# A change to a kernel

A Trainium2 kernel in raw Bass for eight cores. Each change is traced through the code before it is run; then its result is given, and at the end why.

## The inputs

The reference program's inputs, by name, type and shape, before any split over the cores:

~~~text
x: float32 [1, 2048, 256]
ctx_768: float32 [1, 1601, 192]
g_xattn: float32 [1]
g_ffn: float32 [1]
L0_xattn_Wq: float32 [256, 256]
L0_xattn_bq: float32 [256]
L0_xattn_Wk: float32 [192, 256]
L0_xattn_bk: float32 [256]
L0_xattn_Wv: float32 [192, 256]
L0_xattn_bv: float32 [256]
L0_xattn_Wo: float32 [256, 256]
L0_xattn_bo: float32 [256]
L0_ffn_router_W: float32 [2, 256, 6]
L0_ffn_router_b: float32 [2, 6]
L0_ffn_gate_bias: float32 [2, 6]
L0_ffn_exp_Wup: float32 [6, 256, 256]
L0_ffn_exp_bup: float32 [6, 256]
L0_ffn_exp_Wg: float32 [6, 256, 256]
L0_ffn_exp_bg: float32 [6, 256]
L0_ffn_exp_Wdown: float32 [6, 256, 256]
L0_ffn_exp_bdown: float32 [6, 256]
L0_ffn_share_Wup: float32 [256, 512]
L0_ffn_share_bup: float32 [512]
L0_ffn_share_Wg: float32 [256, 256]
L0_ffn_share_bg: float32 [256]
L0_ffn_share_Wdown: float32 [256, 256]
L0_ffn_share_bdown: float32 [256]
L0_ffn_norm_w: float32 [2, 256]
~~~

## The kernel

This version passes the check below. Parts that the changes do not touch are left out, as marked.

~~~python
from contextlib import ExitStack
import numpy as np
import concourse.bass as bass
from concourse import mybir
F32 = mybir.dt.float32
F32R = mybir.dt.float32r
ALU = mybir.AluOpType
ACT = mybir.ActivationFunctionType
AX = mybir.AxisListType
CORES = 8
P = 128
D = 256
C = D // P
NTOK = 2048
TOK = NTOK // CORES
TILES = TOK // P
DC = 192
DR = DC - P
KEYS = 1601
KPAD = KEYS + 1
KB = (KEYS + P - 1) // P
YN_HALF = (range(0, 7), range(7, KB))
SW = KEYS // 4
SB = [(0, SW), (SW, 2 * SW), (2 * SW, 3 * SW), (3 * SW, KPAD)]
TGRP = [range(0, 2), range(2, 6), range(6, 9), range(9, KB)]
NE = 6
ROUNDS = 2
UNITS = 2 + NE
SHARED = (1, 2)
DOWNS = UNITS - 1
DCOUNT = DOWNS - 1 + TILES
SCALE = 1.0 / float(np.sqrt(D // 8))
LN_EPS = 1e-5
RMS_EPS = 1e-6
A, B, E, A_LO = 0, 1, 2, 3
Y, YB, Y_LO, YE = 0, 1, 2, 3
PASSES = ((A, Y), (A_LO, Y), (A, Y_LO), (B, YB), (E, YE))
ONE_HI, ONE_LO = 64, 96
HI, LO = 0, 1
SUM_COL = DC
KW = 2 * P + DR
WQ = 0
WK = WQ + C * D
WV = WK + C * KW
WO = WV + C * D
WA = WO + C * D
WARM = 2 * P
ATT_PARTS = (slice(WQ, WV), slice(WV, WO), slice(WO, WA))
MAT = C * D
WMATS = [3, 4] + [3] * (NE - 1)
WSETS = len(WMATS)
LATE_SETS = (5, 6)
SPLIT_ORDER = [(0, 0), (1, 0), (0, 1), (1, 1), (1, 2), (2, 0), (3, 0), (2, 1), (0, 2), (4, 0), (3, 1), (1, 3),
               (5, 0), (4, 1), (2, 2), (6, 0), (5, 1), (3, 2), (6, 1), (4, 2), (5, 2), (6, 2)]
BEFORE_NORM = 5
BQ = 0
BU = BQ + C
BG = BU + C * UNITS
NCOL = BG + C * UNITS
R_RB = 0
R_GB = R_RB + NE * ROUNDS
R_G = R_GB + NE * ROUNDS
NROW = R_G + 2
W_HI, W_LO, W_HI2 = 0, 32, 64
TWO_HI, TWO_LO = 31, 96
LN_BANKS, Q_BANKS, Z_BANKS, VO_BANK = (0, 3), (1, 2), (0, 3, 1), 6
SCORE = ((4, 5, 6, 7), (0, 1, 2, 3))
SCORE_ORDER = [(0, 0), (1, 0), (0, 1), (1, 1), (0, 2), (0, 3), (1, 2), (1, 3)]
U_BANK, UT_BANK, OUT_BANK = (4, 7), 5, (6, 4)
H_BANKS, G_BANKS, D_BANKS, R_BANK = (0, 1, 2), (3, 4), (5, 6), 7
XS_BANKS = (D_BANKS[0], G_BANKS[1])
WARM_START, WARM_GAP, WARM_NORM = 22, 3, 16
def weight_set(k):
    return k if k < SHARED[1] else k - 1
def up_mat(k):
    return 1 if k == SHARED[1] else 0
def gate_mat(k):
    return 2 if k in SHARED else 1
def down_mat(k):
    return 3 if k in SHARED else 2
def down_index(r, k):
    return DOWNS * r + (0 if k == 0 else k - 1)
def expert(k):
    return 0 if k == 0 else k - len(SHARED)
def late_unit(k):
    return 0 if k == 3 else k - 2
def wait(eng, sem, value):
    if value > 0:
        eng.wait_ge(sem, value)
def build(nc, x, ctxT, ctx, w_att, b_o, w_ffn, cols, rows, w_router, b_down, norm_rows, out):
    with ExitStack() as stack:
        place = [(nc.sbuf_base + 31) // 32 * 32]
        def at(name, shape, dt, offset):
            return nc.alloc_sbuf_tensor_at(name, shape, dt, offset=offset)
        def sb(name, shape, dt=F32):
            size = 4 * int(np.prod(shape[1:]))
            t = at(name, shape, dt, place[0])
            place[0] += (size + 31) // 32 * 32
            return t
        def sem(name):
            return stack.enter_context(nc.semaphore(name))
        colp = sb("colp", [P, NCOL])
# ... lines 103 to 131 left out
        rt_eq = sb("rt_eq", [P, TILES, NE, NE])
        rt_s = sb("rt_s", [P, TILES])
        rt_w = sb("rt_w", [P, TILES, NE])
        rt_n = sb("rt_n", [P, TILES, NE])
        rt_wf = sb("rt_wf", [P, TILES, NE])
        x_in = sb("x_in", [P, TILES, D])
        u_low = at("u_low", [P, TILES, D], F32, place[0])
        x2 = sb("x2", [P, TILES, D])
        state = sb("state", [P, TILES, D])
        wa = sb("wa", [P, WA])
        bo_rows = sb("bo_rows", [P, C * D])
        wvo_hi = sb("wvo_hi", [P, C, D], F32R)
        wvo_lo = sb("wvo_lo", [P, C, D], F32R)
        yn_raw = at("yn_raw", [P, KB, 2, DC], F32, place[0])
        yn = sb("yn", [P, KB, 2, DC], F32R)
        u32 = at("u32", [P, TILES, D], F32, place[0])
        ln_xn = sb("ln_xn", [P, TILES, D])
        xn_t = sb("xn_t", [P, C, TOK])
        q32 = sb("q32", [P, C, TOK])
        zt = sb("zt", [P, 4, TOK], F32R)
        uT_hi = sb("uT_hi", [P, TILES, C, P], F32R)
        uT_lo = sb("uT_lo", [P, TILES, C, P], F32R)
        xT_hi = sb("xT_hi", [P, C, TOK], F32R)
        xT_lo = sb("xT_lo", [P, C, TOK], F32R)
        w_hi, w_lo, w_raw = {}, {}, {}
        def place_set(s):
            w_hi[s] = sb(f"w_hi{s}", [P, WMATS[s] * MAT], F32R)
            w_raw[s] = at(f"w_raw{s}", [P, WMATS[s] * MAT], F32, place[0])
            w_lo[s] = sb(f"w_lo{s}", [P, WMATS[s] * MAT], F32R)
        for s in range(WSETS):
            if s not in LATE_SETS:
                place_set(s)
        shared = place[0]
        yk = sb("yk", [P, 4, KPAD], F32R)
        end = place[0]
        place[0] = shared
        for s in LATE_SETS:
# ... lines 169 to 189 left out
        ps = stack.enter_context(nc.psum_tensor("ps", [P, 8, 512], F32))
        def router_part(first, square=False):
            n = TILES * NE * (NE if square else 1)
            part = ps[:, R_BANK, TOK + first:TOK + first + n]
            if square:
                return part.rearrange("p (t a b) -> p t a b", t=TILES, a=NE)
            return part.rearrange("p (t a) -> p t a", t=TILES)
        g_ps, b_ps = (router_part(TILES * NE * i) for i in range(2))
        gt_ps, eq_ps = (router_part(TILES * NE * (2 + NE * i), True) for i in range(2))
        c_ps = router_part(TILES * NE * (2 + 2 * NE))
        ld_cols, ld_rows, ld_norm, ld_bo, ld_small = (sem(n) for n in (
            "ld_cols", "ld_rows", "ld_norm", "ld_bo", "ld_small"))
        ld_x = sem("ld_x")
        ld_wa = [sem(f"ld_wa{n}") for n in range(len(ATT_PARTS))]
        ld_y = [sem(f"ld_y{b}") for b in range(len(SB))]
        ld_yn = [sem(f"ld_yn{h}") for h in range(2)]
        ld_w = [[sem(f"ld_w{s}_{m}") for m in range(WMATS[s])] for s in range(WSETS)]
        out_done = sem("out_done")
        zeroed, ident_done, warm_done, pads_done, tri_done, half_done, one_rows, twos, small_hi, small_lo = (sem(n) for n in (
            "zeroed", "ident_done", "warm_done", "pads_done", "tri_done", "half_done", "one_rows", "twos", "small_hi", "small_lo"))
        y_lo, ye_lo, yn_split_hi, yn_split_lo = (sem(n) for n in ("y_lo", "ye_lo", "yn_split_hi", "yn_split_lo"))
        y_hi = [sem(f"y_hi{b}") for b in range(len(SB))]
        w_split_hi = [sem(f"w_split_hi{s}") for s in range(WSETS)]
        w_split_lo = [sem(f"w_split_lo{s}") for s in range(WSETS)]
        tanh_done = sem("tanh_done")
        ln_st, ln_ag, ln_var, ln_rs, ln_done, lnT_mm, lnT_act, lnT_dve = (sem(n) for n in (
            "ln_st", "ln_ag", "ln_var", "ln_rs", "ln_done", "lnT_mm", "lnT_act", "lnT_dve"))
        q_mm, q_act, q_dve, z_mm, z_act, z_dve = (sem(n) for n in ("q_mm", "q_act", "q_dve", "z_mm", "z_act", "z_dve"))
        wvo_mm, wvo_sum, wvo_act, wvo_dve = (sem(n) for n in ("wvo_mm", "wvo_sum", "wvo_act", "wvo_dve"))
        s_mm, s_max, s_max4, s_neg, s_exp = (sem(n) for n in ("s_mm", "s_max", "s_max4", "s_neg", "s_exp"))
        t_mm, t_act, t_dve = (sem(n) for n in ("t_mm", "t_act", "t_dve"))
        sum_done, inv_done, gate_done, u_part, u_mm, u_dve, uT_mm, uT_act, uT_dve, o_mm, o_x2, x2_kept = (sem(n) for n in (
            "sum_done", "inv_done", "gate_done", "u_part", "u_mm", "u_dve", "uT_mm", "uT_act", "uT_dve", "o_mm", "o_x2", "x2_kept"))
        xT_mm, xs_act, xs_dve = (sem(n) for n in ("xT_mm", "xs_act", "xs_dve"))
        h_mm, h_act, h_dve, g_mm, g_act, a_mul, a_sum, a_act, a_dve, a_pool, d_mm = (sem(n) for n in (
            "h_mm", "h_act", "h_dve", "g_mm", "g_act", "a_mul", "a_sum", "a_act", "a_dve", "a_pool", "d_mm"))
        y_dve = [sem(f"y_dve{t}") for t in range(TILES)]
        r_mm, r_chain, r_tanh, r_sig, r_ready, wT_mm, wT_act = (sem(n) for n in (
            "r_mm", "r_chain", "r_tanh", "r_sig", "r_ready", "wT_mm", "wT_act"))
        eps_done, sq_act, ms_pool, y_norm, e_w, f_dve = (sem(n) for n in (
            "eps_done", "sq_act", "ms_pool", "y_norm", "e_w", "f_dve"))
        def f(ap):
            return ap.bitcast(F32)
        def mat(m):
            return slice(m * MAT, m * MAT + MAT)
        def raw_block(b):
            lo, hi = SB[b]
            return y_raw[:, 2 * lo:2 * hi].rearrange("p (h n) -> p h n", h=2)
        def yn_half(v, h):
            return v[:, YN_HALF[h][0]:YN_HALF[h][-1] + 1, :]
        def attended(t):
            return ps[:, OUT_BANK[t], TOK:TOK + D]
        def turned(t):
            return ps[:, XS_BANKS[t], 0:D].rearrange("p (c n) -> p c n", c=C)
        def activations(r, k):
            if k == UNITS - 1:
                return aa
            bank = G_BANKS[(UNITS * r + k) % 2]
            return ps[:, bank, 0:C * TOK].rearrange("p (c n) -> p c n", c=C)
        def down_place(r, k, t):
            if k == UNITS - 1:
                return (H_BANKS[(UNITS * r + k - 1) % 3], G_BANKS[0])[t], 0
            return D_BANKS[down_index(r, k) % 2], t * D
        block = stack.enter_context(nc.Block())
        @block.sync
        def _(sp):
            sp.dma_start(x_in[:], x.rearrange("(p t) d -> p t d", t=TILES)).then_inc(ld_x, 16)
            def attention_weights(n):
                sp.dma_start(wa[:, ATT_PARTS[n]], w_att[:, ATT_PARTS[n]]).then_inc(ld_wa[n], 16)
            def context_block(b):
                lo, hi = SB[b]
                sp.dma_start(y_raw[:, 2 * lo:2 * hi], ctxT[:, 2 * lo:2 * hi]).then_inc(ld_y[b], 16)
            attention_weights(0)
            sp.dma_start(colp[:], cols).then_inc(ld_cols, 16)
            context_block(0)
            context_block(1)
# ... lines 266 to 274 left out
            def weights(s, m):
                first = (sum(WMATS[:s]) + m) * MAT
                sp.dma_start(w_raw[s][:, mat(m)], w_ffn[:, first:first + MAT]).then_inc(ld_w[s][m], 16)
            for s, m in SPLIT_ORDER[:2]:
                weights(s, m)
# ... lines 280 to 295 left out
        def _(pool):
# ... lines 297 to 305 left out
            pool.wait_ge(pads_done, TILES)
            nc.gpsimd.memset(f(yk[DR:P, YE, :]), 1.0).then_inc(one_rows, 1)
            pool.wait_ge(one_rows, 1)
            pool.wait_ge(half_done, 1)
            def ln_root(n, t):
                pool.wait_ge(ln_var, TILES * n + t + 1)
                nc.gpsimd.tensor_tensor(rstd[:, n, t:t + 1], var[:, n, t:t + 1], half[:], ALU.pow).then_inc(ln_rs, 1)
# ... lines 313 to 325 left out
            for column in (TWO_HI, TWO_LO):
                nc.gpsimd.memset(wp[:, :, column:column + 1], 2.0).then_inc(twos, 1)
            pool.wait_ge(ye_lo, len(SB))
            for h in range(2):
                pool.wait_ge(yn_split_hi, h + 1)
                nc.gpsimd.tensor_tensor(yn_half(yn[:, :, LO, :], h), yn_half(yn_raw[:, :, LO, :], h), f(yn_half(yn[:, :, HI, :], h)),
                                        ALU.subtract).then_inc(yn_split_lo, 1)
            pool.wait_ge(ld_small, 96)
            by_half = wr[:].rearrange("p u c h e -> p h (u c) e")
# ... lines 335 to 338 left out
            nc.gpsimd.tensor_tensor(by_half[:, 1], raw, f(wr[:]).rearrange("p u c h e -> p h (u c) e")[:, 0],
                                    ALU.subtract).then_inc(small_lo, 1)
            pool.wait_ge(small_lo, 1)
            nc.gpsimd.tensor_copy(bd[0:W_HI2, :], f(bd_hi[0:W_HI2, :])).then_inc(small_lo, 1)
            pool.wait_ge(small_lo, 2)
            nc.gpsimd.tensor_tensor(bd[W_HI2:P, :], bd_raw[W_HI2:P, :], f(bd_hi[W_HI2:P, :]), ALU.subtract).then_inc(small_lo, 1)
            pool.wait_ge(small_lo, 3)
            def set_low(s, m):
                pool.wait_ge(w_split_hi[s], m + 1)
                nc.gpsimd.tensor_tensor(w_lo[s][:, mat(m)], w_raw[s][:, mat(m)], f(w_hi[s][:, mat(m)]),
                                        ALU.subtract).then_inc(w_split_lo[s], 1)
            for s, m in SPLIT_ORDER[:BEFORE_NORM]:
                set_low(s, m)
# ... lines 352 to 357 left out
            def norm_root(r, t):
                pool.wait_ge(sq_act, TILES * r + t + 1)
                nc.gpsimd.tensor_tensor(root[:, t:t + 1], sums[:, t:t + 1], half[:], ALU.pow).then_inc(ms_pool, 1)
            for r in range(ROUNDS):
                m = down_index(r, UNITS - 1)
                pool.wait_ge(a_act, C * m + 1)
                nc.gpsimd.tensor_tensor(a_lo[:, m % 3, 0], aa[:, 0], f(a_hi[:, m % 3, 0]), ALU.subtract).then_inc(a_pool, 1)
                for t in range(TILES):
                    if r:
                        pool.wait_ge(y_norm, t + 1)
                    norm_root(r, t)
        @block.scalar
        def _(act):
            def context_high(b):
                lo, hi = SB[b]
                act.wait_ge(ld_y[b], 16)
                nc.scalar.copy(yk[:, Y:YB + 1, lo:hi], raw_block(b)).then_inc(y_hi[b], 1)
            def rows_high(h):
                act.wait_ge(ld_yn[h], 16)
                nc.scalar.copy(yn_half(yn[:, :, HI, :], h), yn_half(yn_raw[:, :, LO, :], h)).then_inc(yn_split_hi, 1)
            def set_high(s, m):
                act.wait_ge(ld_w[s][m], 16)
                nc.scalar.copy(w_hi[s][:, mat(m)], w_raw[s][:, mat(m)]).then_inc(w_split_hi[s], 1)
            act.wait_ge(lnT_mm, 1)
            nc.scalar.copy(xn_t[:, 0, :], ps[:, LN_BANKS[0], 0:TOK]).then_inc(lnT_act, 1)
            act.wait_ge(ld_cols, 16)
            act.wait_ge(q_mm, 1)
            nc.scalar.activation(q32[:, 0, :], ps[:, Q_BANKS[0], 0:TOK], ACT.Identity, bias=colp[:, BQ:BQ + 1]).then_inc(q_act, 1)
            def keys_high(part):
                act.wait_ge(z_mm, part + 1)
                nc.scalar.copy(zt[:, part, :], ps[:, Z_BANKS[part], 0:TOK]).then_inc(z_act, 1)
            keys_high(A)
            keys_high(B)
            keys_high(E)
            context_high(2)
            context_high(3)
            rows_high(0)
            def exponent(t):
                act.wait_ge(s_neg, t + 1)
                first = SCORE[t][0]
                nc.scalar.activation(prob[t][:, 0:3 * SW].rearrange("p (b n) -> p b n", b=3), ps[:, first:first + 3, 0:SW],
                                     ACT.Exp, bias=negm[:, t:t + 1], scale=SCALE,
                                     accum_out=rsum[:, t:t + 1]).then_inc(s_exp, 1)
                nc.scalar.activation(prob[t][:, 3 * SW:KEYS], ps[:, first + 3, 0:KEYS - 3 * SW], ACT.Exp,
                                     bias=negm[:, t:t + 1], scale=SCALE,
                                     accum_out=rsum2[:, t:t + 1]).then_inc(s_exp, 1)
            def probs_high(t, i):
                n, k0 = len(TGRP[i]) * P, TGRP[i][0] * P
                act.wait_ge(t_mm, 4 * t + i + 1)
                nc.scalar.copy(pT_hi[t][:, k0:k0 + n], ps[:, SCORE[t][i], 0:n]).then_inc(t_act, 1)
            def values_high(t):
                act.wait_ge(uT_mm, t + 1)
                nc.scalar.copy(uT_hi[:, t], ps[:, UT_BANK, t * D:t * D + D].rearrange("p (c n) -> p c n", c=C)).then_inc(uT_act, 1)
            def sets_high(first, end):
                for s, m in SPLIT_ORDER[first:end]:
                    set_high(s, m)
# ... lines 414 to 417 left out
            exponent(1)
            act.wait_ge(ld_rows, 16)
            nc.scalar.activation(tanh_g[:], rowp[:, R_G:R_G + 2], ACT.Tanh).then_inc(tanh_done, 1)
            sets_high(0, 1)
# ... lines 422 to 425 left out
            probs_high(1, 3)
            act.wait_ge(wvo_sum, 1)
            nc.scalar.copy(wvo_hi[:], ps[:, VO_BANK, :].rearrange("p (c n) -> p c n", c=C)).then_inc(wvo_act, 1)
            sets_high(1, 3)
            act.wait_ge(half_done, 1)
            nc.scalar.activation(warm[:], half[:], ACT.Silu)
            sets_high(3, 5)
            values_high(1)
            sets_high(5, 11)
            def input_high(r, t):
                act.wait_ge(xT_mm, TILES * r + t + 1)
                nc.scalar.copy(xT_hi[:, :, t * P:t * P + P], turned(t)).then_inc(xs_act, 1)
            def keep_attended(t):
                act.wait_ge(xs_dve, TILES)
                nc.scalar.copy(x2[:, t, :], attended(t)).then_inc(x2_kept, 1)
            def after_up(r, k):
                n = UNITS * r + k
                wait(act, g_mm, n - 1)
                act.wait_ge(h_mm, n + 1)
                for c in range(C):
                    nc.scalar.activation(h_hi[:, n % 2, c, :], ps[:, H_BANKS[n % 3], c * TOK:c * TOK + TOK], ACT.Identity,
                                         bias=colp[:, BU + C * k + c:BU + C * k + c + 1]).then_inc(h_act, 1)
            def after_gate(r, k):
                n = UNITS * r + k
                wait(act, a_mul, C * (n - 1))
                act.wait_ge(g_mm, n + 1)
                for c in range(C):
                    nc.scalar.activation(sg[:, n % 2, c, :], ps[:, G_BANKS[n % 2], c * TOK:c * TOK + TOK], ACT.Silu,
                                         bias=colp[:, BG + C * k + c:BG + C * k + c + 1]).then_inc(g_act, 1)
            def activated_high(r, k):
                n, m = UNITS * r + k, down_index(r, k)
                if m >= 3:
                    round_, unit = divmod(m - 3, DOWNS)
                    act.wait_ge(d_mm, DCOUNT * round_ + unit + 1 + (TILES - 1 if unit == DOWNS - 1 else 0))
                if k == UNITS - 1:
                    for c in range(C):
                        act.wait_ge(a_mul, C * n + c + 1)
                        nc.scalar.copy(a_hi[:, m % 3, c], aa[:, c]).then_inc(a_act, 1)
                else:
                    if k == SHARED[1]:
                        act.wait_ge(a_sum, r + 1)
                    else:
                        act.wait_ge(a_mul, C * n + C)
                    nc.scalar.copy(a_hi[:, m % 3], activations(r, k)).then_inc(a_act, C)
            def squares(r, t):
                act.wait_ge(eps_done, 1)
                act.wait_ge(y_dve[t], DOWNS * (r + 1))
                nc.scalar.activation(sq[:, t, :], acc[:, t, :], ACT.Square, scale=1.0 / float(np.sqrt(D)), accum_out=sums[:, t:t + 1]).then_inc(sq_act, 1)
            LATER = [14, 15, 17, 18, 19, 20, 21, 22, 22]
            for r in range(ROUNDS):
# ... lines 476 to 484 left out
                for k in range(UNITS):
                    if k == 4:
                        act.wait_ge(wT_mm, r + 1)
                        nc.scalar.copy(wT[:], ps[:, R_BANK, 0:TOK]).then_inc(wT_act, 1)
                    if k < UNITS - 1:
                        after_up(r, k + 1)
# ... lines 491 to 493 left out
                    if k == 1:
                        act.wait_ge(r_sig, r + 1)
                        nc.scalar.activation(rt_w[:], rt_w[:], ACT.Tanh, scale=0.5).then_inc(r_tanh, 1)
                    if k == 3:
# ... lines 498 to 505 left out
        def _(dve):
            nc.vector.memset(f(warm_rows[:]), 1.0).then_inc(warm_done, 1)
            for t in range(TILES):
                if t == 0:
                    dve.wait_ge(ld_x, 16)
                nc.vector.bn_stats(bn6[:, 0, t, :], x_in[:, t, :]).then_inc(ln_st, 1)
                dve.wait_ge(ln_st, t + 1)
                nc.vector.bn_aggr(mv[:, 0, t, :], bn6[:, 0, t, :]).then_inc(ln_ag, 1)
                dve.wait_ge(ln_ag, t + 1)
                nc.vector.tensor_scalar(var[:, 0, t:t + 1], mv[:, 0, t, 1:2], LN_EPS, None, ALU.add).then_inc(ln_var, 1)
            def context_low_a(b):
                lo, hi = SB[b]
                dve.wait_ge(y_hi[b], 1)
                nc.vector.tensor_tensor(yk[:, Y_LO, lo:hi], raw_block(b)[:, 0], f(yk[:, Y, lo:hi]), ALU.subtract).then_inc(y_lo, 1)
            def context_low_b(b):
                lo, hi = SB[b]
                nc.vector.tensor_tensor(yk[0:DR, YE, lo:hi], raw_block(b)[0:DR, 1], f(yk[0:DR, YB, lo:hi]),
                                        ALU.subtract).then_inc(ye_lo, 1)
            for t in range(TILES):
                dve.wait_ge(ln_rs, t + 1)
                nc.vector.tensor_scalar(ln_xn[:, t, :], x_in[:, t, :], mv[:, 0, t, 0:1], rstd[:, 0, t:t + 1],
                                        ALU.subtract, ALU.mult).then_inc(ln_done, 1)
            dve.wait_ge(lnT_mm, C)
            nc.vector.tensor_copy(xn_t[:, 1, :], ps[:, LN_BANKS[1], 0:TOK]).then_inc(lnT_dve, 1)
            dve.wait_ge(ld_cols, 16)
            dve.wait_ge(q_mm, C)
            nc.vector.tensor_scalar(q32[:, 1, :], ps[:, Q_BANKS[1], 0:TOK], colp[:, BQ + 1:BQ + 2], None, ALU.add).then_inc(q_dve, 1)
            def keys_low(part, rows_, column):
                dve.wait_ge(z_act, part + 1)
                nc.vector.tensor_tensor(zt[rows_, column, :], ps[rows_, Z_BANKS[part], 0:TOK], f(zt[rows_, part, :]),
                                        ALU.subtract).then_inc(z_dve, 1)
            context_low_a(0)
            dve.wait_ge(one_rows, 1)
            context_low_b(0)
            keys_low(A, slice(0, P), A_LO)
            keys_low(B, slice(DR, P), B)
            keys_low(E, slice(ONE_LO, ONE_LO + 1), E)
            for b in (1, 2, 3):
                context_low_a(b)
                context_low_b(b)
            def bank_max(t, b):
                lo, hi = SB[b]
                dve.wait_ge(s_mm, SCORE_ORDER.index((t, b)) + 1)
                nc.vector.tensor_reduce(bmax[:, t, b:b + 1], ps[:, SCORE[t][b], 0:min(hi, KEYS) - lo], AX.X,
                                        ALU.max).then_inc(s_max, 1)
            def neg_max(t):
                dve.wait_ge(s_max, len(SB) * (t + 1))
                nc.vector.tensor_reduce(rmax[:, t:t + 1], bmax[:, t, :], AX.X, ALU.max).then_inc(s_max4, 1)
                dve.wait_ge(s_max4, t + 1)
                nc.vector.tensor_scalar(negm[:, t:t + 1], rmax[:, t:t + 1], -SCALE, None, ALU.mult).then_inc(s_neg, 1)
            def probs_low(t, i):
                n, k0 = len(TGRP[i]) * P, TGRP[i][0] * P
                dve.wait_ge(t_act, 4 * t + i + 1)
                nc.vector.tensor_tensor(pT_lo[t][:, k0:k0 + n], ps[:, SCORE[t][i], 0:n], f(pT_hi[t][:, k0:k0 + n]),
                                        ALU.subtract).then_inc(t_dve, 1)
            def weight_sum(t):
                return u32[:, t, SUM_COL:SUM_COL + 1]
            def total(t):
                one = slice(t, t + 1)
                dve.wait_ge(s_exp, 2 * t + 2)
                if t == 0:
                    dve.wait_ge(zeroed, 6)
                nc.vector.tensor_scalar(weight_sum(t), rsum[:, one], rsum2[:, one], None, ALU.add).then_inc(sum_done, 1)
            def inverse(t):
                one = slice(t, t + 1)
                dve.wait_ge(sum_done, t + 1)
                nc.vector.reciprocal(rinv[:, one], weight_sum(t)).then_inc(inv_done, 1)
                dve.wait_ge(inv_done, t + 1)
                if t == 0:
                    dve.wait_ge(tanh_done, 1)
                nc.vector.tensor_scalar(scale_out[:, one], rinv[:, one], tanh_g[:, 0:1], None, ALU.mult).then_inc(gate_done, 1)
            def values(t):
                dve.wait_ge(u_mm, t + 1)
                nc.vector.tensor_copy(u_low[:, t, 0:DC], ps[:, U_BANK[t], DC:2 * DC]).then_inc(u_part, 1)
                dve.wait_ge(u_part, t + 1)
                nc.vector.tensor_tensor(u32[:, t, 0:DC], ps[:, U_BANK[t], 0:DC], u_low[:, t, 0:DC], ALU.add).then_inc(u_dve, 1)
            def values_low(t):
                dve.wait_ge(uT_act, t + 1)
                nc.vector.tensor_tensor(uT_lo[:, t], ps[:, UT_BANK, t * D:t * D + D].rearrange("p (c n) -> p c n", c=C),
                                        f(uT_hi[:, t]), ALU.subtract).then_inc(uT_dve, 1)
            def residual(t):
                dve.wait_ge(o_mm, t + 1)
                dve.wait_ge(gate_done, t + 1)
                nc.vector.scalar_tensor_tensor(out=attended(t), in0=attended(t), scalar=scale_out[:, t:t + 1],
                                               in1=x_in[:, t, :], op0=ALU.mult, op1=ALU.add).then_inc(o_x2, 1)
                dve.wait_ge(o_x2, t + 1)
                nc.vector.bn_stats(bn6[:, 1, t, :], attended(t)).then_inc(ln_st, 1)
            def variance(t):
                dve.wait_ge(ln_st, TILES + t + 1)
                nc.vector.bn_aggr(mv[:, 1, t, :], bn6[:, 1, t, :]).then_inc(ln_ag, 1)
                dve.wait_ge(ln_ag, TILES + t + 1)
                nc.vector.tensor_scalar(var[:, 1, t:t + 1], mv[:, 1, t, 1:2], LN_EPS, None, ALU.add).then_inc(ln_var, 1)
            def normed(t):
                dve.wait_ge(ln_rs, TILES + t + 1)
                nc.vector.tensor_scalar(state[:, t, :], attended(t), mv[:, 1, t, 0:1], rstd[:, 1, t:t + 1],
                                        ALU.subtract, ALU.mult).then_inc(ln_done, 1)
            for t in range(TILES):
                for b in range(len(SB)):
# ... lines 604 to 615 left out
            dve.wait_ge(ld_bo, 16)
            nc.vector.tensor_tensor(ps[:, VO_BANK, :], ps[:, VO_BANK, :], bo_rows[:], ALU.add).then_inc(wvo_sum, 1)
            probs_low(1, 2)
            probs_low(1, 3)
            inverse(0)
            dve.wait_ge(wvo_act, 1)
            nc.vector.tensor_tensor(wvo_lo[:], ps[:, VO_BANK, :].rearrange("p (c n) -> p c n", c=C), f(wvo_hi[:]),
                                    ALU.subtract).then_inc(wvo_dve, 1)
            total(1)
            inverse(1)
# ... lines 626 to 633 left out
            def input_low(r, t):
                dve.wait_ge(xs_act, TILES * r + t + 1)
                nc.vector.tensor_tensor(xT_lo[:, :, t * P:t * P + P], turned(t), f(xT_hi[:, :, t * P:t * P + P]),
                                        ALU.subtract).then_inc(xs_dve, 1)
            def h_low(r, k):
                n = UNITS * r + k
                dve.wait_ge(h_act, C * n + C)
                for c in range(C):
                    nc.vector.scalar_tensor_tensor(out=h_lo[:, n % 2, c, :], in0=ps[:, H_BANKS[n % 3], c * TOK:c * TOK + TOK],
                                                   scalar=colp[:, BU + C * k + c:BU + C * k + c + 1],
                                                   in1=f(h_hi[:, n % 2, c, :]), op0=ALU.add, op1=ALU.subtract).then_inc(h_dve, 1)
            def activated(r, k):
                n, m = UNITS * r + k, down_index(r, k)
                if k == UNITS - 1:
                    wait(dve, a_pool, r)
                for c in range(C):
                    dve.wait_ge(g_act, C * n + (c + 1 if k in (SHARED[0], UNITS - 1) else C))
                    dst = as0[:, c, :] if k == SHARED[0] else activations(r, k)[:, c, :]
                    nc.vector.scalar_tensor_tensor(out=dst, in0=ps[:, H_BANKS[n % 3], c * TOK:c * TOK + TOK],
                                                   scalar=colp[:, BU + C * k + c:BU + C * k + c + 1],
                                                   in1=sg[:, n % 2, c, :], op0=ALU.add, op1=ALU.mult).then_inc(a_mul, 1)
            def shared_sum(r):
                dve.wait_ge(a_mul, C * (UNITS * r + SHARED[1]) + C)
                nc.vector.tensor_tensor(activations(r, SHARED[1]), activations(r, SHARED[1]), as0[:], ALU.add).then_inc(a_sum, 1)
            def activated_low(r, k):
                m = down_index(r, k)
                chunks = slice(1, C) if k == UNITS - 1 else slice(0, C)
                dve.wait_ge(a_act, C * m + C)
                nc.vector.tensor_tensor(a_lo[:, m % 3, chunks], activations(r, k)[:, chunks], f(a_hi[:, m % 3, chunks]),
                                        ALU.subtract).then_inc(a_dve, C)
            CHAIN = 13
            def link(instruction, r, step):
                instruction.then_inc(r_chain, 1)
                dve.wait_ge(r_chain, CHAIN * r + step)
            def selected(r):
                def per_tile(first):
                    return rowp[:, first + r * NE:first + r * NE + NE].unsqueeze(1).broadcast_to([P, TILES, NE])
# ... lines 671 to 676 left out
                link(nc.vector.tensor_tensor(g_ps, gates[:, :, NE:2 * NE], rt_g[:], ALU.add), r, 2)
                nc.vector.tensor_tensor(b_ps, g_ps, per_tile(R_GB), ALU.add).then_inc(r_chain, 1)
                link(nc.vector.tensor_tensor(rt_b[:], g_ps, per_tile(R_GB), ALU.add), r, 4)
                mine = b_ps.unsqueeze(3).broadcast_to([P, TILES, NE, NE])
# ... lines 681 to 684 left out
            def gate_difference(r):
                link(nc.vector.tensor_tensor(rt_eq[:], gt_ps, rt_eq[:], ALU.add), r, 8)
                link(nc.vector.tensor_reduce(rt_n[:], rt_eq[:], AX.X, ALU.add), r, 9)
                link(nc.vector.scalar_tensor_tensor(out=rt_w[:], in0=rt_n[:], scalar=2.0, in1=g_ps,
                                                    op0=ALU.is_lt, op1=ALU.mult), r, 10)
                link(nc.vector.tensor_reduce(rt_s[:], rt_w[:], AX.X, ALU.add), r, 11)
                nc.vector.scalar_tensor_tensor(out=rt_w[:], in0=g_ps, scalar=2.0,
                                               in1=rt_s[:].unsqueeze(2).broadcast_to([P, TILES, NE]),
                                               op0=ALU.mult, op1=ALU.subtract).then_inc(r_sig, 1)
                nc.vector.tensor_scalar(c_ps, rt_n[:], 2.0, 0.5, ALU.is_lt, ALU.mult).then_inc(r_chain, 1)
            def route(r):
# ... lines 696 to 699 left out
                nc.vector.scalar_tensor_tensor(out=rt_wf[:], in0=rt_w[:], scalar=1.0, in1=c_ps,
                                               op0=ALU.add, op1=ALU.mult).then_inc(r_chain, 1)
                dve.wait_ge(r_chain, CHAIN * r + CHAIN)
                if r == 0:
# ... lines 704 to 706 left out
                dve.wait_ge(r_ready, 2 * r + 1)
                nc.vector.tensor_tensor(wp[:, :, W_LO:W_LO + NE], rt_wf[:], wp[:, :, W_HI:W_HI + NE], ALU.subtract).then_inc(r_ready, 1)
            def accumulate(r, k, tiles=range(TILES)):
                m = down_index(r, k)
                if k == 0:
                    dve.wait_ge(ln_done if r == 0 else y_norm, 2 * TILES if r == 0 else TILES * r)
                    dve.wait_ge(r_chain, CHAIN * r + CHAIN)
                for t in tiles:
# ... lines 715 to 723 left out
                    if k == SHARED[1]:
                        nc.vector.tensor_tensor(acc[:, t, 0:D], part, acc[:, t, 0:D], ALU.add).then_inc(y_dve[t], 1)
                    else:
                        nc.vector.scalar_tensor_tensor(out=acc[:, t, 0:D], in0=part, scalar=rt_wf[:, t, expert(k):expert(k) + 1],
                                                       in1=before[:, t, 0:D], op0=ALU.mult, op1=ALU.add).then_inc(y_dve[t], 1)
            for r in range(ROUNDS):
                for t in range(TILES):
# ... lines 731 to 768 left out
            for t in range(TILES):
                dve.wait_ge(ms_pool, TILES * last + t + 1)
                dve.wait_ge(e_w, t + 1)
                nc.vector.scalar_tensor_tensor(out=x2[:, t, :], in0=state[:, t, :], scalar=root[:, t:t + 1], in1=x2[:, t, :],
                                               op0=ALU.mult, op1=ALU.add).then_inc(f_dve, 1)
        @block.tensor
        def _(pe):
            def passes(dst, pairs, start=False, stop=False):
                for i, (left, right) in enumerate(pairs):
                    last = nc.tensor.matmul(dst, left, right, start=(start and i == 0), stop=(stop and i == len(pairs) - 1))
                return last
            def with_moving_high(terms):
                return [pair for wh, wl, vh, vl in terms for pair in ((wh, vh), (wl, vh))]
            def with_moving_low(terms):
                return [(wh, vl) for wh, wl, vh, vl in terms]
            def with_stationary_high(terms):
                return [pair for wh, wl, vh, vl in terms for pair in ((wh, vh), (wh, vl))]
            def with_stationary_low(terms):
                return [(wl, vh) for wh, wl, vh, vl in terms]
            def keep_warm(n, bank):
                for _ in range(n):
                    nc.tensor.matmul(ps[:, bank, 0:WARM], warm_rows[:, 0:P], warm_rows[:], start=True, stop=True)
            pe.wait_ge(warm_done, 1)
            keep_warm(WARM_START, SCORE[0][3])
            pe.wait_ge(ident_done, 1)
            pe.wait_ge(ln_done, TILES)
            for t in range(TILES):
                for c in range(C):
                    m = nc.tensor.transpose(ps[:, LN_BANKS[c], t * P:t * P + P], ln_xn[:, t, c * P:c * P + P], ident[:])
                    if t == TILES - 1:
                        m.then_inc(lnT_mm, 1)
            keep_warm(WARM_GAP, SCORE[0][3])
            pe.wait_ge(ld_wa[0], 16)
            for e in range(C):
                for c in range(C):
                    if e == 0:
                        pe.wait_ge(lnT_act if c == 0 else lnT_dve, 1)
                    start = WQ + c * D + e * P
                    m = nc.tensor.matmul(ps[:, Q_BANKS[e], 0:TOK], wa[:, start:start + P], xn_t[:, c, :],
                                         start=(c == 0), stop=(c == C - 1))
                m.then_inc(q_mm, 1)
            keep_warm(WARM_GAP, SCORE[0][3])
            for part in (A, B, E):
                for c in range(C):
                    pe.wait_ge(q_act if c == 0 else q_dve, 1)
                    start = WK + c * KW + {A: 0, B: P, E: P + DR}[part]
                    m = nc.tensor.matmul(ps[:, Z_BANKS[part], 0:TOK], wa[:, start:start + P], q32[:, c, :],
                                         start=(c == 0), stop=(c == C - 1))
                m.then_inc(z_mm, 1)
            def value_weights():
                pe.wait_ge(ld_wa[1], 16)
                pe.wait_ge(ld_wa[2], 16)
                pe.wait_ge(t_dve, 4)
                for j in range(C):
                    for c in range(C):
                        start = WV + c * D + j * P
                        m = nc.tensor.matmul(ps[:, VO_BANK, j * D:j * D + D], wa[:, start:start + P], wa[:, WO + c * D:WO + c * D + D],
                                             start=(c == 0), stop=(c == C - 1))
                m.then_inc(wvo_mm, 1)
            def scores(t, b, which):
                lo, hi = SB[b]
                for n in which:
                    left, right = PASSES[n]
                    if t == 0:
                        if b == 0 and n == 0:
                            pe.wait_ge(z_act, 1)
                        if b == 0 and left in (A_LO, B, E):
                            pe.wait_ge(z_dve, {A_LO: 1, B: 2, E: 3}[left])
                        if n == 0:
                            pe.wait_ge(y_hi[b], 1)
# ... lines 839 to 855 left out
            def prob_transposes(t):
                pe.wait_ge(pads_done, TILES)
                for i, group in enumerate(TGRP):
                    pe.wait_ge(s_exp, 2 * t + (1 if (group[-1] + 1) * P <= 3 * SW else 2))
                    for n, kb in enumerate(group):
                        m = nc.tensor.transpose(ps[:, SCORE[t][i], n * P:n * P + P], prob[t][:, kb * P:kb * P + P], ident[:])
                    m.then_inc(t_mm, 1)
# ... lines 863 to 879 left out
            def value_transposes(t):
                pe.wait_ge(u_dve, t + 1)
                if t == 0:
                    pe.wait_ge(t_dve, 2)
                for c in range(C):
                    m = nc.tensor.transpose(ps[:, UT_BANK, t * D + c * P:t * D + c * P + P], u32[:, t, c * P:c * P + P], ident[:])
                m.then_inc(uT_mm, 1)
            def attention_out(t):
                pe.wait_ge(uT_act, t + 1)
                if t == 0:
                    pe.wait_ge(wvo_dve, 1)
                    pe.wait_ge(t_dve, 3)
                terms = [(uT_hi[:, t, c, :], uT_lo[:, t, c, :], wvo_hi[:, c, :], wvo_lo[:, c, :]) for c in range(C)]
                passes(attended(t), with_stationary_high(terms), start=True)
                pe.wait_ge(uT_dve, t + 1)
                passes(attended(t), with_stationary_low(terms), stop=True).then_inc(o_mm, 1)
            def input_transposes(r, t):
                if r == 0:
                    pe.wait_ge(ln_done, TILES + t + 1)
                    pe.wait_ge(t_dve, 4 * t + 4)
                else:
                    pe.wait_ge(y_norm, TILES * (r - 1) + t + 1)
                for c in range(C):
                    m = nc.tensor.transpose(ps[:, XS_BANKS[t], c * P:c * P + P], state[:, t, c * P:c * P + P], ident[:])
                m.then_inc(xT_mm, 1)
# ... lines 905 to 920 left out
            def w(s, m, c, e):
                start = (m * C + c) * D + e * P
                return w_hi[s][:, start:start + P], w_lo[s][:, start:start + P]
# ... lines 924 to 988 left out
            def gates(t):
                return ps[:, R_BANK, t * P:t * P + 2 * NE]
            def gates_of_high(r, t):
                pe.wait_ge(xs_act, TILES * r + t + 1)
                if r == 0:
                    pe.wait_ge(small_lo, 1)
                else:
                    pe.wait_ge(wT_act, r)
                for c in range(C):
                    nc.tensor.matmul(gates(t), xT_hi[:, c, t * P:t * P + P], wr[:, r, c, :, :].rearrange("p h e -> p (h e)"),
                                     start=(c == 0), stop=False)
            def gates_of_low(r, t):
                pe.wait_ge(xs_dve, TILES * r + t + 1)
                for c in range(C):
                    m = nc.tensor.matmul(gates(t)[:, 0:NE], xT_lo[:, c, t * P:t * P + P], wr[:, r, c, HI, :],
                                         start=False, stop=(c == C - 1))
                m.then_inc(r_mm, 1)
            def router_weights(r):
                pe.wait_ge(r_ready, 2 * (r + 1))
                for t in range(TILES):
                    m = nc.tensor.transpose(ps[:, R_BANK, t * P:t * P + P], wp[:, t, :], ident[:])
                m.then_inc(wT_mm, 1)
# ... lines 1011 to 1030 left out
def kernel(**inputs):
# ... lines 1032 to 1034 left out
    def rows_by_partition(w):
        k = w.shape[0] // P
        return w.reshape(k, P, w.shape[1]).transpose(1, 0, 2).reshape(P, k * w.shape[1])
    def columns(v):
        return v.reshape(-1, C, P).transpose(2, 0, 1).reshape(P, -1)
    y = a["ctx_768"][0]
    yT = np.zeros((DC, KPAD), y.dtype)
    yT[:, :KEYS] = y.T
    ctxT = np.stack([yT[:P], np.concatenate([yT[P:], yT[P:]])], axis=1)
    ctxT = np.concatenate([ctxT[:, :, lo:hi].reshape(P, -1) for lo, hi in SB], axis=1)
    ctx = np.zeros((KB * P, DC), y.dtype)
    ctx[:KEYS] = y
    ctx = ctx.reshape(KB, P, DC).transpose(1, 0, 2)
    wk, bk = a["L0_xattn_Wk"].T, a["L0_xattn_bk"]
    keys = np.zeros((D, KW), wk.dtype)
    keys[:, :DC], keys[:, DC:DC + DR], keys[:, DC + ONE_HI], keys[:, DC + ONE_LO] = wk, wk[:, P:], bk, bk
    wv = np.zeros((D, D), wk.dtype)
    wv[:, :DC], wv[:, SUM_COL] = a["L0_xattn_Wv"].T, a["L0_xattn_bv"]
    w_att = np.concatenate([rows_by_partition(w) for w in (
        a["L0_xattn_Wq"], keys, wv, a["L0_xattn_Wo"])], axis=1)
    experts = [[a["L0_ffn_exp_Wup"][e], a["L0_ffn_exp_Wg"][e], a["L0_ffn_exp_Wdown"][e]] for e in range(NE)]
    shared = [a["L0_ffn_share_Wup"][:, 0:D], a["L0_ffn_share_Wup"][:, D:2 * D], a["L0_ffn_share_Wg"], a["L0_ffn_share_Wdown"]]
    ws = sum([experts[0], shared] + experts[1:], [])
    w_ffn = np.concatenate([rows_by_partition(m) for m in ws], axis=1)
    sbg = a["L0_ffn_share_bg"]
    bup, bg = a["L0_ffn_exp_bup"], a["L0_ffn_exp_bg"]
    cols = np.concatenate([columns(v) for v in (
        a["L0_xattn_bq"], bup[:1], a["L0_ffn_share_bup"], bup[1:], bg[:1], sbg, sbg, bg[1:])], axis=1)
    rows = np.concatenate([a["L0_ffn_router_b"].reshape(-1), a["L0_ffn_gate_bias"].reshape(-1), a["g_xattn"], a["g_ffn"]])[None, :]
    w_router = a["L0_ffn_router_W"].reshape(ROUNDS, C, P, NE).transpose(2, 0, 1, 3).reshape(P, -1)
    repeated = {"ctxT": ctxT, "ctx": ctx, "w_att": w_att, "b_o": a["L0_xattn_bo"][None, :], "w_ffn": w_ffn, "cols": cols,
                "rows": rows, "w_router": w_router,
                "b_down": np.concatenate([a["L0_ffn_exp_bdown"], a["L0_ffn_share_bdown"][None]]),
                "norm_rows": a["L0_ffn_norm_w"].reshape(1, -1)}
    assert w_att.shape == (P, WA) and cols.shape == (P, NCOL) and rows.shape == (1, NROW)
    repeated = {k: np.ascontiguousarray(v) for k, v in repeated.items()}
    x = a["x"][0]
    in_maps = [{"x": np.ascontiguousarray(x[i * TOK:(i + 1) * TOK]), **repeated} for i in range(CORES)]
    nc = bacc.Bacc("TRN2", target_bir_lowering=False, num_devices=CORES)
    args = [nc.dram_tensor(k, v.shape, mybir.dt.from_np(v.dtype), kind="ExternalInput").ap() for k, v in in_maps[0].items()]
    o = nc.dram_tensor("out", (TOK, D), F32, kind="ExternalOutput").ap()
# ... lines 1076 to 1079 left out
~~~

## The check

Each version is built for the chip and then run in the instruction-level simulator with its race detector on. The run must end, and the outputs must be finite and agree with the reference within bounds. A version can fail by a data race, a semaphore race, a deadlock, NaN or inf, wrong values, a read of memory that it has not written, or a refusal by the build. The simulator fills memory that was never written with NaN and refuses most reads of bytes that still belong to an earlier tile.

## Change 1, to the kernel above

~~~diff
--- before.py
+++ after.py
@@ -63,13 +63,13 @@
 NROW = R_G + 2
 W_HI, W_LO, W_HI2 = 0, 32, 64
 TWO_HI, TWO_LO = 31, 96
-LN_BANKS, Q_BANKS, Z_BANKS, VO_BANK = (0, 3), (1, 2), (0, 3, 1), 6
+LN_BANKS, QK_BANKS, Z_BANKS, ZB_BANK, VO_BANK = (0, 3), (1, 2), (0, 3, 1), 4, 6
 SCORE = ((4, 5, 6, 7), (0, 1, 2, 3))
 SCORE_ORDER = [(0, 0), (1, 0), (0, 1), (1, 1), (0, 2), (0, 3), (1, 2), (1, 3)]
 U_BANK, UT_BANK, OUT_BANK = (4, 7), 5, (6, 4)
 H_BANKS, G_BANKS, D_BANKS, R_BANK = (0, 1, 2), (3, 4), (5, 6), 7
 XS_BANKS = (D_BANKS[0], G_BANKS[1])
-WARM_START, WARM_GAP, WARM_NORM = 22, 3, 16
+WARM_START, WARM_GAP, WARM_NORM = 17, 3, 16
 def weight_set(k):
     return k if k < SHARED[1] else k - 1
 def up_mat(k):
@@ -147,7 +147,8 @@
         u32 = at("u32", [P, TILES, D], F32, place[0])
         ln_xn = sb("ln_xn", [P, TILES, D])
         xn_t = sb("xn_t", [P, C, TOK])
-        q32 = sb("q32", [P, C, TOK])
+        wqk = sb("wqk", [P, C, KW])
+        zb = sb("zb", [P, 3])
         zt = sb("zt", [P, 4, TOK], F32R)
         uT_hi = sb("uT_hi", [P, TILES, C, P], F32R)
         uT_lo = sb("uT_lo", [P, TILES, C, P], F32R)
@@ -214,7 +215,8 @@
         tanh_done = sem("tanh_done")
         ln_st, ln_ag, ln_var, ln_rs, ln_done, lnT_mm, lnT_act, lnT_dve = (sem(n) for n in (
             "ln_st", "ln_ag", "ln_var", "ln_rs", "ln_done", "lnT_mm", "lnT_act", "lnT_dve"))
-        q_mm, q_act, q_dve, z_mm, z_act, z_dve = (sem(n) for n in ("q_mm", "q_act", "q_dve", "z_mm", "z_act", "z_dve"))
+        qk_mm, qk_act, qk_dve, zb_mm, zb_dve, z_mm, z_act, z_dve = (sem(n) for n in (
+            "qk_mm", "qk_act", "qk_dve", "zb_mm", "zb_dve", "z_mm", "z_act", "z_dve"))
         wvo_mm, wvo_sum, wvo_act, wvo_dve = (sem(n) for n in ("wvo_mm", "wvo_sum", "wvo_act", "wvo_dve"))
         s_mm, s_max, s_max4, s_neg, s_exp = (sem(n) for n in ("s_mm", "s_max", "s_max4", "s_neg", "s_exp"))
         t_mm, t_act, t_dve = (sem(n) for n in ("t_mm", "t_act", "t_dve"))
@@ -378,14 +380,15 @@
             def set_high(s, m):
                 act.wait_ge(ld_w[s][m], 16)
                 nc.scalar.copy(w_hi[s][:, mat(m)], w_raw[s][:, mat(m)]).then_inc(w_split_hi[s], 1)
+            act.wait_ge(qk_mm, 1)
+            nc.scalar.copy(wqk[:, 0, :], ps[:, QK_BANKS[0], 0:KW]).then_inc(qk_act, 1)
             act.wait_ge(lnT_mm, 1)
             nc.scalar.copy(xn_t[:, 0, :], ps[:, LN_BANKS[0], 0:TOK]).then_inc(lnT_act, 1)
-            act.wait_ge(ld_cols, 16)
-            act.wait_ge(q_mm, 1)
-            nc.scalar.activation(q32[:, 0, :], ps[:, Q_BANKS[0], 0:TOK], ACT.Identity, bias=colp[:, BQ:BQ + 1]).then_inc(q_act, 1)
             def keys_high(part):
+                act.wait_ge(zb_dve, part + 1)
                 act.wait_ge(z_mm, part + 1)
-                nc.scalar.copy(zt[:, part, :], ps[:, Z_BANKS[part], 0:TOK]).then_inc(z_act, 1)
+                nc.scalar.activation(zt[:, part, :], ps[:, Z_BANKS[part], 0:TOK], ACT.Identity,
+                                     bias=zb[:, part:part + 1]).then_inc(z_act, 1)
             keys_high(A)
             keys_high(B)
             keys_high(E)
@@ -525,15 +528,18 @@
                 dve.wait_ge(ln_rs, t + 1)
                 nc.vector.tensor_scalar(ln_xn[:, t, :], x_in[:, t, :], mv[:, 0, t, 0:1], rstd[:, 0, t:t + 1],
                                         ALU.subtract, ALU.mult).then_inc(ln_done, 1)
+            dve.wait_ge(qk_mm, C)
+            nc.vector.tensor_copy(wqk[:, 1, :], ps[:, QK_BANKS[1], 0:KW]).then_inc(qk_dve, 1)
             dve.wait_ge(lnT_mm, C)
             nc.vector.tensor_copy(xn_t[:, 1, :], ps[:, LN_BANKS[1], 0:TOK]).then_inc(lnT_dve, 1)
-            dve.wait_ge(ld_cols, 16)
-            dve.wait_ge(q_mm, C)
-            nc.vector.tensor_scalar(q32[:, 1, :], ps[:, Q_BANKS[1], 0:TOK], colp[:, BQ + 1:BQ + 2], None, ALU.add).then_inc(q_dve, 1)
+            for part in (A, B, E):
+                dve.wait_ge(zb_mm, part + 1)
+                nc.vector.tensor_copy(zb[:, part:part + 1], ps[:, ZB_BANK, part:part + 1]).then_inc(zb_dve, 1)
             def keys_low(part, rows_, column):
                 dve.wait_ge(z_act, part + 1)
-                nc.vector.tensor_tensor(zt[rows_, column, :], ps[rows_, Z_BANKS[part], 0:TOK], f(zt[rows_, part, :]),
-                                        ALU.subtract).then_inc(z_dve, 1)
+                nc.vector.scalar_tensor_tensor(out=zt[rows_, column, :], in0=ps[rows_, Z_BANKS[part], 0:TOK],
+                                               scalar=zb[rows_, part:part + 1], in1=f(zt[rows_, part, :]),
+                                               op0=ALU.add, op1=ALU.subtract).then_inc(z_dve, 1)
             context_low_a(0)
             dve.wait_ge(one_rows, 1)
             context_low_b(0)
@@ -790,6 +796,21 @@
                     nc.tensor.matmul(ps[:, bank, 0:WARM], warm_rows[:, 0:P], warm_rows[:], start=True, stop=True)
             pe.wait_ge(warm_done, 1)
             keep_warm(WARM_START, SCORE[0][3])
+            def key_columns(part):
+                return WK + {A: 0, B: P, E: P + DR}[part]
+            def query_bias(part):
+                for c in range(C):
+                    first = key_columns(part) + c * KW
+                    m = nc.tensor.matmul(ps[:, ZB_BANK, part:part + 1], wa[:, first:first + P], colp[:, BQ + c:BQ + c + 1],
+                                         start=(c == 0), stop=(c == C - 1))
+                m.then_inc(zb_mm, 1)
+            pe.wait_ge(ld_wa[0], 16)
+            for e in range(C):
+                for c in range(C):
+                    first = WQ + c * D + e * P
+                    m = nc.tensor.matmul(ps[:, QK_BANKS[e], 0:KW], wa[:, first:first + P], wa[:, WK + c * KW:WK + c * KW + KW],
+                                         start=(c == 0), stop=(c == C - 1))
+                m.then_inc(qk_mm, 1)
             pe.wait_ge(ident_done, 1)
             pe.wait_ge(ln_done, TILES)
             for t in range(TILES):
@@ -797,24 +818,20 @@
                     m = nc.tensor.transpose(ps[:, LN_BANKS[c], t * P:t * P + P], ln_xn[:, t, c * P:c * P + P], ident[:])
                     if t == TILES - 1:
                         m.then_inc(lnT_mm, 1)
-            keep_warm(WARM_GAP, SCORE[0][3])
-            pe.wait_ge(ld_wa[0], 16)
-            for e in range(C):
-                for c in range(C):
-                    if e == 0:
+            pe.wait_ge(ld_cols, 16)
+            query_bias(A)
+            keep_warm(2, SCORE[0][3])
+            for part in (A, B, E):
+                for c in range(C):
+                    if part == A:
+                        pe.wait_ge(qk_act if c == 0 else qk_dve, 1)
                         pe.wait_ge(lnT_act if c == 0 else lnT_dve, 1)
-                    start = WQ + c * D + e * P
-                    m = nc.tensor.matmul(ps[:, Q_BANKS[e], 0:TOK], wa[:, start:start + P], xn_t[:, c, :],
-                                         start=(c == 0), stop=(c == C - 1))
-                m.then_inc(q_mm, 1)
-            keep_warm(WARM_GAP, SCORE[0][3])
-            for part in (A, B, E):
-                for c in range(C):
-                    pe.wait_ge(q_act if c == 0 else q_dve, 1)
-                    start = WK + c * KW + {A: 0, B: P, E: P + DR}[part]
-                    m = nc.tensor.matmul(ps[:, Z_BANKS[part], 0:TOK], wa[:, start:start + P], q32[:, c, :],
+                    first = key_columns(part) - WK
+                    m = nc.tensor.matmul(ps[:, Z_BANKS[part], 0:TOK], wqk[:, c, first:first + P], xn_t[:, c, :],
                                          start=(c == 0), stop=(c == C - 1))
                 m.then_inc(z_mm, 1)
+                if part != A:
+                    query_bias(part)
             def value_weights():
                 pe.wait_ge(ld_wa[1], 16)
                 pe.wait_ge(ld_wa[2], 16)
@@ -1051,7 +1068,7 @@
     wv = np.zeros((D, D), wk.dtype)
     wv[:, :DC], wv[:, SUM_COL] = a["L0_xattn_Wv"].T, a["L0_xattn_bv"]
     w_att = np.concatenate([rows_by_partition(w) for w in (
-        a["L0_xattn_Wq"], keys, wv, a["L0_xattn_Wo"])], axis=1)
+        a["L0_xattn_Wq"].T, keys, wv, a["L0_xattn_Wo"])], axis=1)
     experts = [[a["L0_ffn_exp_Wup"][e], a["L0_ffn_exp_Wg"][e], a["L0_ffn_exp_Wdown"][e]] for e in range(NE)]
     shared = [a["L0_ffn_share_Wup"][:, 0:D], a["L0_ffn_share_Wup"][:, D:2 * D], a["L0_ffn_share_Wg"], a["L0_ffn_share_Wdown"]]
     ws = sum([experts[0], shared] + experts[1:], [])
~~~

### Trace

1. The diff in order.
 - Constants: `Q_BANKS` becomes `QK_BANKS = (1, 2)`, new `ZB_BANK = 4`, `WARM_START` 22 to 17.
 - SBUF: `q32` (2048 B per partition) is replaced by `wqk` (2·320·4 = 2560 B) and `zb` (12 B, padded to 32).
 - Semaphores: the `q_*` three go; `qk_mm, qk_act, qk_dve, zb_mm, zb_dve` come.
 - ACT: copies bank 1 to `wqk[:, 0]` before the `xn_t` copy; `ld_cols` wait removed; `keys_high` waits on `zb_dve` and adds a bias.
 - DVE: copies bank 2 to `wqk[:, 1]`; `ld_cols` wait removed; three copies from bank 4 to `zb`; `keys_low` becomes an add and subtract.
 - PE: product of Wq and K into banks 1 and 2, `query_bias` into bank 4 columns 0 to 2, z from `wqk` and `xn_t`.
 - Host: Wq is transposed.

2. Is the algebra kept? Old: q_j = sum_i Wq[i,j] x_i + bq_j, then z = K^T q. New: `wa[:, WQ + c*D + e*P]` holds Wq.T rows j in chunk c and columns i in chunk e. With K as moving operand, bank e becomes (Wq K)[i chunk e, 0:320]. Then z = (Wq K)^T x plus K^T bq. `query_bias` sums over c of K[j chunk c, part columns] against `colp[:, BQ + c]`, which is K^T bq. Equal.

3. Do the indices fit? `key_columns(part) - WK` gives 0, 128 and 192; the last slice ends at 320 = KW. KW of 320 fp32 is 1280 B, inside one bank. `ld_wa[0]` covers `ATT_PARTS[0]` = WQ to WV, so both Wq and K have landed. Closed.

4. Are removed waits missed? ACT later reads `colp` as bias in `after_up`; DVE reads it in `h_low`. PE waits `ld_cols` 16 before `query_bias(A)`; DVE waits `zb_mm` 1, which follows it; ACT waits `zb_dve` 1. The chain covers both engines by `nc.vector.tensor_copy(zb[:, part:part + 1], ...)`. `colp` in PE's own matmul is covered directly.

5. Is there a cycle? PE's `qk_mm` needs only `ld_wa[0]`. DVE reaches `wait_ge(qk_mm, C)` after `ln_done` is 2, so PE's `ln_done` wait is satisfiable. PE's transposes give `lnT_mm` 2, and ACT and DVE then give `lnT_act` and `lnT_dve`. PE raises `zb_mm` 1, 2, 3 with no wait on `zb_dve`; DVE raises `zb_dve` to 3; ACT follows with `z_act` 1, 2, 3; `keys_low` comes after all three copies. No cycle.

6. Are the reused banks 0, 1 and 3 safe? z for A writes bank 0 after `lnT_act`. z for B writes bank 3 after `lnT_dve`, already waited for in A's c = 1. z for E writes bank 1 after `qk_act`. ACT has finished reading each. Closed.

7. Operand legality: `keys_low` has one PSUM tensor input; `zb` and `zt` in SBUF start on the same partition (0, 64 or 96). `zb` is visible to DVE because `z_act` part + 1 follows `zb_dve` part + 1. The ACT bias comes from SBUF. The matmul with one fp32 column is within a bank. All legal.

8. Bank 4: who orders PE and DVE there? PE sequence:
 - `query_bias(A)` writes column 0, `zb_mm` = 1.
 - Warm matmuls go to `SCORE[0][3]` = bank 7. z(A) waits on `qk_act`, `qk_dve`, `lnT_act` and `lnT_dve`.
 - z(B), then `query_bias(B)` writes column 1, `zb_mm` = 2.
 - z(E), then `query_bias(E)` writes column 2, `zb_mm` = 3.
 
 DVE sequence: the `xn_t` copy raises `lnT_dve`, and only then does it wait `zb_mm` 1 and read column 0. So PE's last wait on DVE, `lnT_dve` 1, is earlier than the column 0 read. PE's write of column 1 is unordered with DVE's read of column 0, and its write of column 2 with the reads of columns 0 and 1. The Trainium skill's PSUM page says PE writing and VectorE reading one bank and quadrant at once is a collision even at disjoint columns. Here all four quadrants match. In time, the z matmuls between them leave DVE a fair gap, so an actual overlap is less likely at these two places.

9. And what follows `query_bias(E)`? Bank 4 is also `SCORE[0][0]`, and `SCORE_ORDER` starts with (0, 0). `scores(0, 0, ...)` at n = 0 uses (A, Y), with the printed waits `pe.wait_ge(z_act, 1)` and `pe.wait_ge(y_hi[b], 1)`. `z_act` 1 requires only `zb_dve` 1, that is, the column 0 read. `y_hi[0]` is not raised by the printed DVE code, which itself waits on it after the three `zb` copies; ACT's printed calls cover only blocks 2 and 3, so the raise is in an omitted part. Nothing in printed code ties it to `zb_dve` 3.

10. Does a same-byte overlap result? The score block of SW = 400 columns begins at column 0, so it overwrites column 2, which DVE reads only after `zb_mm` 3. PE raises that on the very matmul before the scores, while DVE still has the semaphore and its copy to do. A write racing a read of the same bytes, close in time. The later pass with A_LO waits `z_dve` 1, which would be ordered after the copies, but the n = 0 pass needs no such wait. Parts of `scores` and its calls are omitted; a hidden wait for `z_act` 3 or `z_dve` 1 before the first pass would cover this place, but no omitted line can name `zb_dve`, as the diff adds none there.

11. Would such a hidden wait rescue step 8? No: the stretch from `query_bias(A)` to `query_bias(E)` is fully printed, and has no wait on DVE past `lnT_dve`.

12. Space and semaphores: SBUF grows by 544 B and two semaphores are added; the SBUF total cannot be formed from printed lines, and the growth is small. The shorter warm start affects only clock state.

13. Weighing: algebra, indices, waits for `colp` and operand rules hold. The fault is bank 4: the first score pass can overwrite column 2 before DVE copies it, and the bias matmuls share the bank with unordered DVE reads. This should be reported as an unordered PE write against a DVE read in PSUM, before any value comparison.

Verdict before the run: it fails with a data race (chance of passing: 8 in 100).

### Result

The version failed with a data race.

~~~text
PsumBankConflict: PSUM bank conflict (core 0): PE WRITE(ps) and the earlier DVE READ(ps) both use PSUM bank 4, partitions 0-31, and nothing orders them: the earlier instruction is DVE instruction #12 and engine PE is only synchronized with DVE instructions through #11.
Prior Instruction I-629 : DVE TensorCopy wait:S[zb_mm]>=1 out=[dt.float32@zb_98_set:[[3, 128], [1, 1]]] in=[dt.float32@ps_set+2048:[[4096, 128], [1, 1]]]  update:S[zb_dve]++1
Current Instruction I-1107 :  PE Matmult out=[dt.float32@ps_set+2049:[[4096, 128], [1, 1]]] in=[dt.float32@colp_49_set:[[34, 128], [1, 1]], dt.float32@wa_88_set+640:[[2176, 128], [1, 128]]] start_tensor_calc=True stop_tensor_calc=False tile_size=(128, 128) tile_position=(0, 0) 
~~~

## Trying a fix

Steps 8 and 9 found this. `query_bias(B)`, I-1107, writes bank 4 column 1 (`ps_set+2049`); DVE #12, I-629, reads column 0. PE's synchronization through #11 ends at the `xn_t` copy. Each bank-4 successor, including the first score pass, needs the preceding `zb_dve` count.

~~~diff
--- before.py
+++ after.py
@@ -832,4 +832,5 @@
                 m.then_inc(z_mm, 1)
                 if part != A:
+                    pe.wait_ge(zb_dve, part)
                     query_bias(part)
             def value_weights():
@@ -850,4 +851,5 @@
                         if b == 0 and n == 0:
                             pe.wait_ge(z_act, 1)
+                            pe.wait_ge(zb_dve, 3)
                         if b == 0 and left in (A_LO, B, E):
                             pe.wait_ge(z_dve, {A_LO: 1, B: 2, E: 3}[left])
~~~

With `A, B, E = 0, 1, 2`, the new waits ask for 1 and 2 copies, then 3 before the first score write. Each required `zb_mm` increment precedes its wait on PE, and DVE needs nothing later from PE to make the copies, so no cycle arises. No space or semaphore is added. The remaining risk is an omitted wait, the SBUF total or a value bound hidden by the first failure; the printed algebra and ordering otherwise hold. Chance of passing: 88 in 100.

The patched version passed the check.

The run confirms that the two added waits together clear the check; the patched version was not run on a chip. The patch cures the fault and keeps the whole change. It gives up letting PE run ahead of DVE's bias copies on bank 4. No run tested either wait alone, so the score-side wait is not proven necessary. That it precedes the first score write rests partly on left-out `scores` lines and calls.

## Why change 1 failed

The deciding rule is on the Trainium skill's PSUM page: two engines that use one bank and quadrant need an order, whatever the columns. Before the change the query bias never passed through PSUM: ACT and DVE added it from `colp` while they emptied the query banks. No bias matmul therefore shared a bank with a read, and by the printed lines bank 4 was first used by the scores.

On a chip nothing arbitrates: overlap raises `PSUM_COLLISION` and can corrupt the read. Whether the accesses actually overlap in time is not run.

The trace in hindsight. The forecast before the first run was right. Step 8 decided it: column 1's write is unordered with the column 0 read, the exact pair reported.

Step 5, "needs only `ld_wa[0]`", is false: `warm_done` 1 is also waited for before it. Step 9, "requires only `zb_dve` 1", is false: `keys_high(A)` also waits for `z_mm` 1. Step 6, "ACT has finished reading each", is false for bank 3: its reader is the DVE copy to `xn_t[:, 1, :]`, and `lnT_dve` orders it. None of these changes the verdict.

Step 10's "on the very matmul before the scores" rests on left-out calls, and step 8's "fair gap" is a timing guess. The failing run settles that column 1's write was unordered with the column 0 read; its message does not name the score overwrite of column 2. The patched version orders both places, but its pass does not show that the score overwrite would have been reported.

To carry over. When a change puts several small PE results in different columns of one PSUM bank and quadrant, and VectorE or ScalarE reads each as it arrives, check that each later PE write waits for the earlier reads, or that the results lie in different banks or quadrants. Then check that the next use of such a bank and quadrant by an engine other than the reader is ordered after its last read.
